# A change to a kernel

A Trainium2 kernel in raw Bass. Each change is traced through the code before it is run; then its result is given, and at the end why.

## The inputs

From the reference program:

~~~python
kernel_name = 'mk_gnn_resnorm_d1_gnn_r8_63f9d4'
_drawn_inputs = setup_inputs
def setup_inputs(seed: int=0):
    np.random.seed(seed)
    _w = jnp.asarray
    def _rec_inputs():
        import jax
        import jax.numpy as jnp
        _gk = jax.random.key(seed)
        x = -0.000202 + 1 * jax.random.normal(jax.random.fold_in(_gk, 1), (6250, 128), jnp.float32)
        src = jax.random.randint(jax.random.fold_in(_gk, 2), (100000,), 0, 6250, jnp.int32)
        dst = jax.random.randint(jax.random.fold_in(_gk, 3), (100000,), 0, 6250, jnp.int32)
        _o = jnp.argsort(dst, stable=True)
        src = src[_o]
        dst = dst[_o]
        edge_attr_128 = -8.16379e-05 + 0.999858 * jax.random.normal(jax.random.fold_in(_gk, 12), (100000, 128), jnp.float32)
        return (x, src, dst, edge_attr_128)
    x, src, dst, edge_attr_128 = _rec_inputs()
    def _L0_gnn_setup():
        import jax, jax.numpy as jnp
        import numpy as np
        N_NODES = 6250
        N_EDGES = 100000
        D_IN = 128
        N_HEADS = 8
        D_OUT = 16
        key = jax.random.key(seed)
        ks = jax.random.split(key, 10)
        HD = N_HEADS * D_OUT
        nfeat = jax.random.normal(ks[0], (N_NODES, D_IN), dtype=jnp.float32)
        efeat = jax.random.normal(ks[1], (N_EDGES, D_IN), dtype=jnp.float32)
        src = jax.random.randint(ks[2], (N_EDGES,), 0, N_NODES, dtype=jnp.int32)
        dst = jax.random.randint(ks[3], (N_EDGES,), 0, N_NODES, dtype=jnp.int32)
        W_fc = jax.random.normal(ks[4], (D_IN, HD), dtype=jnp.float32) * 0.05
        attn_l = jax.random.normal(ks[5], (N_HEADS, D_OUT), dtype=jnp.float32) * 0.05
        attn_r = jax.random.normal(ks[6], (N_HEADS, D_OUT), dtype=jnp.float32) * 0.05
        bias = jnp.zeros((HD,), dtype=jnp.float32)
        W_e = jax.random.normal(ks[7], (D_IN, HD), dtype=jnp.float32) * 0.05
        b_e = jnp.zeros((HD,), dtype=jnp.float32)
        return {'nfeat': nfeat, 'efeat': efeat, 'src': src, 'dst': dst, 'W_fc': W_fc, 'attn_l': attn_l, 'attn_r': attn_r, 'bias': bias, 'W_e': W_e, 'b_e': b_e}
    _L0_gnn_all = _L0_gnn_setup()
    _L0_gnn_in = {k: v for k, v in _L0_gnn_all.items() if k in ('W_fc', 'attn_l', 'attn_r', 'bias', 'W_e', 'b_e')}
    del _L0_gnn_all
    return {'x': x, 'src': src, 'dst': dst, 'edge_attr_128': edge_attr_128, 'L0_gnn_W_fc': _L0_gnn_in['W_fc'], 'L0_gnn_attn_l': _L0_gnn_in['attn_l'], 'L0_gnn_attn_r': _L0_gnn_in['attn_r'], 'L0_gnn_bias': _L0_gnn_in['bias'], 'L0_gnn_W_e': _L0_gnn_in['W_e'], 'L0_gnn_b_e': _L0_gnn_in['b_e']}
def setup_inputs(seed=0):
    import zlib
    import numpy as np
    out = dict(_drawn_inputs(seed))
    spreads = {'L0_gnn_bias': (0.0, 0.1), 'L0_gnn_b_e': (0.0, 0.1)}
    factors = {'L0_gnn_attn_l': 3.013, 'L0_gnn_attn_r': 8.0}
    for name, (base, spread) in spreads.items():
        noise = np.random.default_rng([zlib.crc32(name.encode()), seed]).standard_normal(out[name].shape)
        drawn = base * np.exp(spread * noise) if base else spread * noise
        out[name] = jnp.asarray(drawn.astype(out[name].dtype))
    for name, factor in factors.items():
        out[name] = (out[name] * factor).astype(out[name].dtype)
    return out
~~~

## The kernel

This version passes the check below. Parts that the changes do not touch are left out, as marked.

~~~python
import numpy as np
import concourse.bass as bass
from concourse import mybir
from contextlib import ExitStack
F32 = mybir.dt.float32
I32 = mybir.dt.int32
BF16 = mybir.dt.bfloat16
ENG = mybir.EngineType
ALU = mybir.AluOpType
ACT = mybir.ActivationFunctionType
AX = mybir.AxisListType
P = 128
BIG = float(2.0 ** 100)
# ... lines 14 to 16 left out
SLOPE = 0.2
def top(v):
    return v.bitcast(BF16)[..., 1::2]
class Chain:
    def __init__(self, eng, sem, base):
        self.eng, self.sem, self.base, self.n = eng, sem, base, 0
    def done(self, ins):
        ins.then_inc(self.sem, 1)
        self.n += 1
    def after(self):
        self.eng.wait_ge(self.sem, self.base + self.n)
def gat_layer(nc, x, src, dst, ef, w_fc, attn_l, attn_r, bias, w_e, b_e, out):
    N, D = x.shape
    H, DH = attn_l.shape
    EPAD = src.shape[0]
    ET = EPAD // P
    NT = -(-N // P)
    TAIL = N - (NT - 1) * P
    MC = 16
    COLS = ET + NT + (-(ET + NT)) % MC
    NM = COLS // MC
    NB = -(-COLS // P)
    CP = NB * P
    KD = NT
    RING = 3
    Q = 4
    QC = MC // Q
    ONE, HF, EX, ROW = D, D + 1, 2 * D + 1, 2 * D + 1 + H
    RS = ROW + 1
# ... lines 46 to 54 left out
    with ExitStack() as ctx:
        def sb(name, shape, dt=F32):
            return ctx.enter_context(nc.sbuf_tensor(name, shape, dt))
        def sem(name):
            return ctx.enter_context(nc.semaphore(name))
# ... lines 60 to 62 left out
        acc = sb("acc", [P, (NT + 1) * RS])
        rows = sb("rows", [P, RING, MC, RS])
        S = sb("S", [P, RING, MC, P])
        Sb = sb("Sb", [P, RING, MC, P], BF16)
        ST = sb("ST", [P, MC, P], BF16)
        er_tab = sb("er_tab", [P, (NT + 1) * H])
        er_rest = sb("er_rest", [P, 2, (NT + 1) * H])
        er3 = sb("er3", [P, (NT + 1) * 3 * H], BF16)
        ident_b = sb("ident_b", [P, P], BF16)
        ident = sb("ident", [P, P])
        iota_row = sb("iota_row", [P, P])
        ones_row = sb("ones_row", [1, P])
        dlocT = sb("dlocT", [P, CP])
        lastT = sb("lastT", [P, CP])
        startT = sb("startT", [P, CP])
        srcT = sb("srcT", [P, CP], I32)
# ... lines 79 to 86 stand in the diff
        start_rep = sb("start_rep", [P, MC, H])
        el_now = sb("el_now", [P, MC, H])
        startS = sb("startS", [P, P])
        runmax = sb("runmax", [P, P])
        V = sb("V", [P, MC, 3, H + 1])
        absent = sb("absent", [P, MC])
        muH = sb("muH", [P, H, MC])
        kf_rep = sb("kf_rep", [P, H, MC])
        kb_rep = sb("kb_rep", [P, H, MC])
        upmax = sb("upmax", [P, P])
        MH3 = sb("MH3", [P, 3, H, MC])
        MH = MH3[:, 0, :, :]
        carry = sb("carry", [P, H])
        m_old = sb("m_old", [P, H])
        fz = sb("fz", [P, 2, H])
        fl = sb("fl", [P, 2, H])
        fd = sb("fd", [P, H])
        fac = sb("fac", [P, H])
        erS = sb("erS", [P, P])
        zz = sb("zz", [P, 2, P])
        zl = sb("zl", [P, 2, P])
        zd = sb("zd", [P, P])
# ... lines 109 to 134 left out
        kmrow_b = acc[0:1, 3 * CP:4 * CP]
# ... lines 136 to 141 left out
        t_i = sb("t_i", [P, NB], I32)
        k_i = sb("k_i", [P, NB], I32)
# ... lines 144 to 146 left out
        ps_main = [ps_pair[:, 0:BANK], ps_pair[:, BANK:2 * BANK]]
        ps_st = [bank("ps_st0"), bank("ps_st1")]
        ps_x = bank("ps_x")
        ps_f = bank("ps_f")
        ps_e = bank("ps_e")
        ps_t = bank("ps_t")
        el_t, start_t = ps_x[:, 0:P], ps_x[:, P:2 * P]
        run_e, mu = ps_f[:, 0:P], ps_f[:, P:P + MC * (H + 1)]
        er_e, mx_e = ps_e[:, 0:P], ps_e[:, P:2 * P]
        s_id0, s_id, s_iota, s_one = sem("s_id0"), sem("s_id"), sem("s_iota"), sem("s_one")
        s_w, s_bias, s_first = sem("s_w"), sem("s_bias"), sem("s_first")
        s_wcat = sem("s_wcat")
        s_xz = sem("s_xz")
        s_x = [sem("s_x0"), sem("s_x1")]
        s_xt, s_xtc, s_hf, s_hfc = sem("s_xt"), sem("s_xtc"), sem("s_hf"), sem("s_hfc")
        s_er = sem("s_er")
        s_tab = [sem("s_tab0"), sem("s_tab1")]
        s_pre = sem("s_pre")
        s_stb, s_stbc = sem("s_stb"), sem("s_stbc")
        s_ti, s_dg, s_sg, s_tk, s_tkr = sem("s_ti"), sem("s_dg"), sem("s_sg"), sem("s_tk"), sem("s_tkr")
        s_cols = sem("s_cols")
        s_tt, s_ttc = sem("s_tt"), sem("s_ttc")
        s_kmr, s_km, s_kmc = sem("s_kmr"), sem("s_km"), sem("s_kmc")
        s_init = sem("s_init")
# ... lines 171 to 184 stand in the diff
        s_sq, s_var, s_std, s_rt = sem("s_sq"), sem("s_var"), sem("s_std"), sem("s_rt")
        block = ctx.enter_context(nc.Block())
        def fin(n):
            return flat[:, n * EB * D:(n + 1) * EB * D].rearrange("p (k d) -> p k d", d=D)
        x_f, hf_f, es_f, o_f, t_f = fin(0), fin(1), fin(2), fin(3), fin(4)
        esT_f = fin(5)
        sm = flat[:, 6 * EB * D:6 * EB * D + 128]
        def small(n):
# ... lines 193 to 201 stand in the diff
            sp.dma_start(w_sb[:, 0:D], w_fc[:, :]).then_inc(s_w, 16)
            sp.dma_start(attn_b[:, 0, :], attn_l.rearrange("h d -> (h d)").partition_broadcast(P)).then_inc(s_w, 16)
            sp.dma_start(attn_b[:, 1, :], attn_r.rearrange("h d -> (h d)").partition_broadcast(P)).then_inc(s_w, 16)
            sp.dma_start(first_i[:, 0:ET], dst.rearrange("(a t e) -> a t e", a=1, e=P)[:, :, 0]).then_inc(s_first, 16)
            def load_x(c, h):
                sp.dma_start(xin[:, h, :, :],
                             x[bass.ds(c * (XC * P), XC * P), :].rearrange("(k p) d -> p k d", p=P)).then_inc(s_x[h], 16)
            def store_table(c, h):
                sp.wait_ge(s_er, (c + 1) * 2)
                sp.dma_start(node_table[bass.ds(c * (XC * P), XC * P), :].rearrange("(k p) w -> p k w", p=P),
# ... lines 212 to 232 left out
            sp.dma_start(ktab[:, :], tk_dram[1:2, :]).then_inc(s_tkr, 16)
            sp.wait_ge(s_tkr, 32)
            sp.wait_ge(s_init, 1)
            def load_ef(m, r, first):
                ts = columns(ENG.SP, ttab, m, MC, ET - 1)
                for q in range(Q):
                    if not first:
                        sp.wait_ge(s_mm, (m - RING) * MC + (q + 1) * QC)
                    for c in range(q * QC, (q + 1) * QC):
                        sp.dma_start(rows[:, r, c, 0:D], ef[bass.ds(ts[c] * P, P), :]).then_inc(s_ef[r], 16)
# ... lines 243 to 247 left out
            def load_fin(b, whole):
                for buf, table in ((x_f, x), (hf_f, node_table)):
# ... lines 250 to 252 left out
                    else:
                        sp.dma_start(buf[:, 0:EB - 1, :], table[b * EB * P:(NT - 1) * P, 0:D]
                                     .rearrange("(k p) d -> p k d", p=P)).then_inc(s_lx, 16)
                        sp.dma_start(buf[0:TAIL, EB - 1, :], table[(NT - 1) * P:N, 0:D]).then_inc(s_lx, 16)
            sp.wait_ge(s_fl, COLS + 1)
# ... lines 258 to 273 left out
        def _(pool):
            nc.gpsimd.memset(ident[:, :], 0.0).then_inc(s_id0, 1)
# ... lines 276 to 280 left out
            nc.gpsimd.iota(tile_i[:, :], [[1, CP]], base=0, channel_multiplier=0).then_inc(s_iota, 1)
            nc.gpsimd.iota(sid_i[:, :], [[P, NB]], base=0, channel_multiplier=1).then_inc(s_iota, 1)
            pool.wait_ge(s_ti, 1)
            for b in range(NB):
                for table, into, s in ((dst, dcol_i, s_dg), (src, scol_i, s_sg)):
                    nc.gpsimd.indirect_dma_start(
                        out=into[:, b, :], out_offset=None, in_=table.rearrange("(t e) -> t e", e=P),
                        in_offset=bass.IndirectOffsetOnAxis(ap=t_i[:, b:b + 1], axis=0)).then_inc(s, 16)
# ... lines 289 to 292 left out
            def gather(m, r, first):
                for q in range(Q):
                    if not first:
                        pool.wait_ge(s_mm, (m - RING) * MC + (q + 1) * QC)
                        pool.sem_inc(s_tick, 1)
                    if q == 0:
                        nc.gpsimd.tensor_copy(src_now[:, r, :], srcT[:, bass.ds(m * MC, MC)]).then_inc(s_idx, 1)
                        pool.wait_ge(s_idx, m + 1)
                        pool.sem_inc(s_tick, 1)
                    for c in range(q * QC, (q + 1) * QC):
                        nc.gpsimd.indirect_dma_start(
                            out=rows[:, r, c, HF:ROW], out_offset=None, in_=node_table[:, :],
                            in_offset=bass.IndirectOffsetOnAxis(ap=src_now[:, r, c:c + 1], axis=0)).then_inc(s_g[r], 16)
# ... lines 306 to 311 left out
        def _(pe):
# ... lines 313 to 315 left out
            def project(c, h, tiles):
                for a in range(tiles):
                    last = nc.tensor.transpose(ps_st[h][:, a * P:(a + 1) * P], xin[:, h, a, :], ident[:, :])
                    last.then_inc(s_xt, 1)
# ... lines 320 to 337 left out
            for b in range(NB):
                for table in (dloc, lastc, startc, scol):
                    if n >= 1:
                        pe.wait_ge(s_ttc, n)
                    nc.tensor.transpose(ps_t[:, 0:P], table[:, b, :], ident[:, :]).then_inc(s_tt, 1)
# ... lines 343 to 353 left out
            def exact(o, one_hot, parts):
                for s, part in enumerate(parts):
                    last = nc.tensor.matmul(o, one_hot, part, start=s == 0, stop=s == 2)
                return last
            def prepare(m, r):
                pe.wait_ge(s_S, m + 1)
                for h in range(2):
                    pe.wait_ge(s_st, m * 2 + h + 1)
                    for a in range(MC // 2):
                        last = nc.tensor.transpose(ps_st[h][:, :].bitcast(BF16)[:, a * P:(a + 1) * P],
                                                   Sb[:, r, h * (MC // 2) + a, :], ident_b[:, :])
                    last.then_inc(s_stp, 1)
                pe.wait_ge(s_st, m * 2 + 4)
                pe.wait_ge(s_ers, m + 1)
                pe.wait_ge(s_ern, m * MC + MC)
                for c in range(MC):
# ... lines 370 to 417 stand in the diff
                                             skip_group_check=True)
                            o = ps_main[0][:, 0:ROW]
                        else:
                            o = ps_pair[:, bass.ds(banks[c] * BANK, ROW)]
# ... lines 422 to 438 stand in the diff
                for a in range(EB):
                    nc.tensor.transpose(ps_st[a // 4][:, (a % 4) * P:(a % 4 + 1) * P], es_f[:, a, :],
                                        ident[:, :]).then_inc(s_est, 1)
                pe.wait_ge(s_estc, 2 * b + 2)
                for a in range(EB):
                    nc.tensor.matmul(ps_main[a // 4][:, (a % 4) * P:(a % 4 + 1) * P], esT_f[:, a, :], we_sb[:, :],
                                     start=True, stop=True).then_inc(s_he, 1)
            with pe.Fori(0, NEB) as b:
                edge_part(b)
        @block.scalar
        def _(act):
            def table_rows(c, h, tiles):
                act.wait_ge(s_xt, c * XC + tiles)
                nc.scalar.activation(xT[:, h, 0:tiles, :].rearrange("p k d -> p (k d)"),
                                     ps_st[h][:, 0:tiles * P], ACT.Copy).then_inc(s_xtc, 1)
# ... lines 454 to 458 left out
            for b in range(NB):
                for table in (dlocT, lastT, startT, srcT):
                    act.wait_ge(s_tt, n + 1)
                    nc.scalar.activation(table[:, b * P:(b + 1) * P], ps_t[:, 0:P], ACT.Copy).then_inc(s_ttc, 1)
                    n += 1
            half = CP // 2
            for a in range(3):
                for j in range(2):
                    n = a * 2 + j
                    act.wait_ge(s_km, n + 1)
                    nc.scalar.activation(kmask[:, a, j * half:(j + 1) * half], ps_main[n % 2][:, 0:half],
                                         ACT.Copy).then_inc(s_kmc, 1)
# ... lines 471 to 482 stand in the diff
            def stage_er(m):
# ... lines 484 to 516 stand in the diff
                    nc.scalar.activation(esT_f[:, 4 * a:4 * a + tiles, :].rearrange("p k d -> p (k d)"),
                                         ps_st[a][:, 0:tiles * P], ACT.Copy).then_inc(s_estc, 1)
                act.wait_ge(s_sq, b + 1)
                nc.scalar.activation(t_f[:, :, :], o_f[:, :, :], ACT.Square).then_inc(s_var, 1)
                act.wait_ge(s_std, b + 1)
                nc.scalar.activation(small(7), small(6), ACT.Sqrt).then_inc(s_rt, 1)
            with act.Fori(0, NEB) as b:
                last_stage(b)
        @block.vector
        def _(dve):
            pre = Chain(dve, s_pre, 0)
# ... lines 528 to 532 left out
            nc.vector.tensor_reduce(w_sb[:, D:WC].rearrange("p (a h) -> p a h", h=H),
                                    wa[:, :, :].rearrange("p a (h d) -> p a h d", d=DH),
                                    AX.X, ALU.add).then_inc(s_wcat, 1)
# ... lines 536 to 540 left out
            nc.vector.tensor_tensor(first_s[:, 0:ET], first_i[:, 0:ET], tile_i[:, 0:ET], ALU.add).then_inc(s_stb, 1)
# ... lines 542 to 544 left out
            def results(c, h, tiles):
                for g in range(-(-tiles // 2)):
# ... lines 547 to 550 left out
                    nc.vector.tensor_scalar(er_tab[:, bass.ds((c * XC + 2 * g) * H, k * H)]
                                            .rearrange("p (k h) -> p k h", h=H), v[:, :, TW:WC], 1.0, None,
                                            ALU.mult).then_inc(s_hfc, 1)
# ... lines 554 to 613 left out
            pre.done(nc.vector.tensor_scalar(kmrow[:, 2, 0:CP - 1], kmrow[:, 0, 1:CP], -BIG, None, ALU.mult))
# ... lines 615 to 617 left out
            by_macro = kmrow.rearrange("p a (m c) -> p a m c", c=MC)
            pre.done(nc.vector.memset(by_macro[:, 1, :, 0:1], -BIG))
            pre.done(nc.vector.memset(by_macro[:, 2, :, MC - 1:MC], -BIG))
            pre.after()
            dve.sem_inc(s_kmr, 1)
            k_mac = krow.rearrange("p (m c) -> p m c", c=MC)
            b_mac = kmrow_b.rearrange("p (m c) -> p m c", c=MC)
# ... lines 625 to 633 stand in the diff
            dve.wait_ge(s_tab[1], NXC // 2 * 16)
            pre.after()
            pre.done(nc.vector.memset(acc[:, :], 0.0))
            pre.done(nc.vector.memset(rows[:, :, :, ONE:ONE + 1], 1.0))
            pre.done(nc.vector.memset(carry[:, :], -BIG))
            pre.after()
            dve.sem_inc(s_init, 1)
            dve.sem_inc(s_fl, 1)
            dve.sem_inc(s_zd, 1)
            def masks(m):
                cols = bass.ds(m * MC, MC)
# ... lines 645 to 652 stand in the diff
                                        dlocT[:, cols].unsqueeze(2).to_broadcast([P, MC, P]),
                                        ALU.is_equal).then_inc(s_S, 1)
            def add_in(m, ks):
                def add(k, bank_):
                    a = acc[:, bass.ds(k * RS, ROW)]
                    return nc.vector.tensor_tensor(a, a, ps_main[bank_][:, 0:ROW], ALU.add)
                with dve.If(ks[MC - 1] - ks[0] < 2):
                    dve.wait_ge(s_mm, m * MC + MC)
                    add(ks[0], 0).then_inc(s_fl, MC // 2)
                    dve.wait_ge(s_fl, m * MC + (MC // 2 + 1))
                    add(ks[MC - 1], 1).then_inc(s_fl, MC // 2)
                with dve.Else():
                    for c in range(MC):
# ... lines 666 to 766 stand in the diff
                return v.unsqueeze(2).to_broadcast([P, EB, D])
            def batch(b, loaded):
                ep = Chain(dve, s_ep, b * EP)
                A = acc[:, bass.ds(b * (EB * RS), EB * RS)].rearrange("p (k w) -> p k w", w=RS)
                cnt = A[:, :, ONE:ONE + 1].rearrange("p k o -> p (k o)")
                ep.done(nc.vector.tensor_scalar(den_f, A[:, :, EX:ROW], DEN_FLOOR, None, ALU.max))
                ep.done(nc.vector.tensor_scalar(small(0), cnt, 1.0, None, ALU.max))
                ep.done(nc.vector.tensor_scalar(small(1), cnt, 1.0, None, ALU.add))
# ... lines 775 to 780 left out
                nc.vector.tensor_tensor(es_f, A[:, :, 0:D], rows_of(small(3)), ALU.mult).then_inc(s_es, 1)
# ... lines 782 to 803 left out
                nc.vector.tensor_tensor(o_f, o_f, rows_of(small(8)), ALU.add).then_inc(s_sq, 1)
# ... lines 805 to 807 left out
                nc.vector.tensor_scalar(small(6), small(5), 1.0 / D, LN_EPS, ALU.mult, ALU.add).then_inc(s_std, 1)
# ... lines 809 to 812 left out
                nc.vector.tensor_tensor(o_f, o_f, rows_of(small(8)), ALU.mult).then_inc(s_o, 1)
# ... lines 814 to 838 left out
~~~

## The check

Each version is built for the chip and then run in the instruction-level simulator with its race detector on. The run must end, and the outputs must be finite and agree with the reference within bounds. A version can fail by a data race, a semaphore race, a deadlock, NaN or inf, wrong values, a read of memory that it has not written, or a refusal by the build. The simulator fills memory that was never written with NaN and refuses most reads of bytes that still belong to an earlier tile.

## Change 1, to the kernel above

~~~diff
--- before.py
+++ after.py
@@ -79,8 +79,7 @@
         kmask = sb("kmask", [P, 3, CP])
         ktab = sb("ktab", [1, CP], I32)
         ttab = sb("ttab", [1, CP], I32)
-        btab = sb("btab", [1, CP], I32)
-        wtab = sb("wtab", [1, CP], I32)
+        btab = sb("btab", [1, CP // MC * (MC + 1)], I32)
         zeros_b = sb("zeros_b", [P, P], BF16)
         er_now = sb("er_now", [P, MC, 3 * H], BF16)
         src_now = sb("src_now", [P, RING, MC], I32)
@@ -171,14 +170,14 @@
         s_idx, s_tick = sem("s_idx"), sem("s_tick")
         s_g = [sem(f"s_g{r}") for r in range(RING)]
         s_ef = [sem(f"s_ef{r}") for r in range(RING)]
-        s_prep, s_S, s_Sf = sem("s_prep"), sem("s_S"), sem("s_Sf")
+        s_prep, s_srep, s_S, s_Sf = sem("s_prep"), sem("s_srep"), sem("s_S"), sem("s_Sf")
         s_stp, s_st = sem("s_stp"), sem("s_st")
         s_ere, s_ers = sem("s_ere"), sem("s_ers")
         s_elc, s_ern = sem("s_elc"), sem("s_ern")
         s_elt, s_starts, s_run, s_rune = sem("s_elt"), sem("s_starts"), sem("s_run"), sem("s_rune")
         s_V, s_mu, s_MH, s_mxe = sem("s_V"), sem("s_mu"), sem("s_MH"), sem("s_mxe")
         s_fd, s_fac, s_zd, s_ex, s_prod = sem("s_fd"), sem("s_fac"), sem("s_zd"), sem("s_ex"), sem("s_prod")
-        s_soft = sem("s_soft")
+        s_soft, s_parts = sem("s_soft"), sem("s_parts")
         s_mm, s_fl = sem("s_mm"), sem("s_fl")
         s_lx, s_ep = sem("s_lx"), sem("s_ep")
         s_es, s_est, s_estc, s_he, s_o, s_out = sem("s_es"), sem("s_est"), sem("s_estc"), sem("s_he"), sem("s_o"), sem("s_out")
@@ -193,9 +192,10 @@
             return sm[:, n * EB:(n + 1) * EB]
         den_f = flat[:, 6 * EB * D + 128:6 * EB * D + 128 + EB * H].rearrange("p (k h) -> p k h", h=H)
         rden_f = flat[:, 6 * EB * D + 256:6 * EB * D + 256 + EB * H].rearrange("p (k h) -> p k h", h=H)
-        def columns(engine, table, m, n, most):
-            return nc.values_load_multi_w_load_instructions(table[0:1, bass.ds(m * MC, n)], engines=(engine,),
+        def columns(engine, table, m, n, most, pitch=MC):
+            return nc.values_load_multi_w_load_instructions(table[0:1, bass.ds(m * pitch, n)], engines=(engine,),
                                                             min_val=0, max_val=most)[1]
+        LOOPS = (NM - 2) // RING
         G16 = MC * 16
         @block.sync
         def _(sp):
@@ -370,48 +370,15 @@
                     last = exact(er_e[:, c * H:(c + 1) * H], ST[:, c, :],
                                  [er_now[:, c, s * H:(s + 1) * H] for s in range(3)])
                 last.then_inc(s_ere, 1)
-            def slot(u, r, rm, round_m, chain, main):
-                if main:
-                    banks = columns(ENG.PE, btab, u - 1, MC, 1)
-                    wide = columns(ENG.PE, wtab, u - 1, 1, KD)[0]
-                if main:
-                    main_q(u - 1, rm, round_m, 0, banks, wide)
-                if chain:
-                    pe.wait_ge(s_prep, u * 3 + 3)
-                    nc.tensor.transpose(start_t, start_rep[:, :, :].rearrange("p c h -> p (c h)"), ident[:, :])
-                    pe.wait_ge(s_elc, u + 1)
-                    nc.tensor.transpose(el_t, el_now[:, :, :].rearrange("p c h -> p (c h)"), ident[:, :]).then_inc(s_elt, 1)
-                if main:
-                    main_q(u - 1, rm, round_m, 1, banks, wide)
-                if chain:
-                    pe.wait_ge(s_run, u + 1)
-                    nc.tensor.transpose(run_e, runmax[:, :], ident[:, :]).then_inc(s_rune, 1)
-                if main:
-                    main_q(u - 1, rm, round_m, 2, banks, wide)
-                if chain:
-                    pe.wait_ge(s_V, u + 1)
+            def sums(m, r, round_m):
+                banks = columns(ENG.PE, btab, m, MC + 1, 1, MC + 1)
+                pe.wait_ge(s_ef[r], round_m)
+                pe.wait_ge(s_Sf, m + 1)
+                pe.wait_ge(s_fl, m * MC + 1)
+                with pe.If(banks[MC] < 1):
                     for c in range(MC):
-                        last = exact(mu[:, c * (H + 1):(c + 1) * (H + 1)], Sb[:, r, c, :],
-                                     [top(V[:, c, s, :]) for s in range(3)])
-                    last.then_inc(s_mu, 1)
-                if main:
-                    main_q(u - 1, rm, round_m, 3, banks, wide)
-                if chain:
-                    pe.wait_ge(s_MH, u + 1)
-                    for c in range(MC):
-                        last = exact(mx_e[:, c * H:(c + 1) * H], ST[:, c, :],
-                                     [top(MH3[:, s, :, :])[:, :, c] for s in range(3)])
-                    last.then_inc(s_mxe, 1)
-                    prepare(u + 1, (r + 1) % RING)
-            def main_q(m, r, round_m, q, banks, wide):
-                if q == 0:
-                    pe.wait_ge(s_ef[r], round_m)
-                    pe.wait_ge(s_Sf, m + 1)
-                    pe.wait_ge(s_fl, m * MC + 1)
-                pe.wait_ge(s_prod, m * Q + q + 1)
-                cs = range(q * QC, (q + 1) * QC)
-                with pe.If(wide < 2):
-                    for c in cs:
+                        if c % QC == 0:
+                            pe.wait_ge(s_prod, m * Q + c // QC + 1)
                         if c == 0:
                             nc.tensor.matmul(ps_main[1][:, 0:ROW], zeros_b[:, :], Sb[:, r, 0:3, :]
                                              .rearrange("p c n -> p (c n)")[:, 0:ROW], start=True, stop=False,
@@ -422,17 +389,72 @@
                         nc.tensor.matmul(o, S[:, r, c, :], rows[:, r, c, 0:ROW], start=c == 0, stop=True,
                                          skip_group_check=True).then_inc(s_mm, 1)
                 with pe.Else():
-                    for c in cs:
+                    for c in range(MC):
+                        if c % QC == 0:
+                            pe.wait_ge(s_prod, m * Q + c // QC + 1)
                         if c > 0:
                             pe.wait_ge(s_fl, m * MC + (c + 1))
                         nc.tensor.matmul(ps_main[0][:, 0:ROW], S[:, r, c, :], rows[:, r, c, 0:ROW],
                                          start=True, stop=True, skip_group_check=True).then_inc(s_mm, 1)
-            prepare(0, 0)
-            slot(0, 0, None, None, True, False)
-            with pe.Fori(0, (NM - 1) // RING) as i:
+            def turn_el(m):
+                pe.wait_ge(s_srep, m + 1)
+                nc.tensor.transpose(start_t, start_rep[:, :, :].rearrange("p c h -> p (c h)"), ident[:, :])
+                pe.wait_ge(s_elc, m + 1)
+                nc.tensor.transpose(el_t, el_now[:, :, :].rearrange("p c h -> p (c h)"), ident[:, :]).then_inc(s_elt, 1)
+            def turn_runs(m):
+                pe.wait_ge(s_run, m + 1)
+                nc.tensor.transpose(run_e, runmax[:, :], ident[:, :]).then_inc(s_rune, 1)
+            def turn_S(m, r):
+                pe.wait_ge(s_S, m + 1)
+                for h in range(2):
+                    pe.wait_ge(s_st, m * 2 + h + 1)
+                    for a in range(MC // 2):
+                        last = nc.tensor.transpose(ps_st[h][:, :].bitcast(BF16)[:, a * P:(a + 1) * P],
+                                                   Sb[:, r, h * (MC // 2) + a, :], ident_b[:, :])
+                    last.then_inc(s_stp, 1)
+            def maxima_to_nodes(m, r):
+                pe.wait_ge(s_V, m + 1)
+                for c in range(MC):
+                    last = exact(mu[:, c * (H + 1):(c + 1) * (H + 1)], Sb[:, r, c, :],
+                                 [top(V[:, c, s, :]) for s in range(3)])
+                last.then_inc(s_mu, 1)
+            def er_to_edges(m):
+                pe.wait_ge(s_st, m * 2 + 4)
+                pe.wait_ge(s_ers, m + 1)
+                pe.wait_ge(s_ern, m * MC + MC)
+                for c in range(MC):
+                    last = exact(er_e[:, c * H:(c + 1) * H], ST[:, c, :],
+                                 [er_now[:, c, s * H:(s + 1) * H] for s in range(3)])
+                last.then_inc(s_ere, 1)
+            def maxima_to_edges(m):
+                pe.wait_ge(s_MH, m + 1)
+                for c in range(MC):
+                    last = exact(mx_e[:, c * H:(c + 1) * H], ST[:, c, :],
+                                 [top(MH3[:, s, :, :])[:, :, c] for s in range(3)])
+                last.then_inc(s_mxe, 1)
+            def slot(u, rn, rm, round_m, begin):
+                if rm is not None:
+                    sums(u - 1, rm, round_m)
+                if begin:
+                    turn_el(u + 1)
+                maxima_to_edges(u)
+                if begin:
+                    turn_runs(u + 1)
+                    turn_S(u + 1, rn)
+                    maxima_to_nodes(u + 1, rn)
+                    er_to_edges(u + 1)
+            turn_el(0)
+            turn_S(0, 0)
+            turn_runs(0)
+            maxima_to_nodes(0, 0)
+            er_to_edges(0)
+            slot(0, 1, None, None, True)
+            with pe.Fori(0, LOOPS) as i:
                 for j in range(RING):
-                    slot(i * RING + (1 + j), (1 + j) % RING, j, i * G16 + G16, True, True)
-            slot(NM, None, (NM - 1) % RING, ((NM - 1) // RING + 1) * G16, False, True)
+                    slot(i * RING + (1 + j), (2 + j) % RING, j, i * G16 + G16, True)
+            for u in range(LOOPS * RING + 1, NM):
+                slot(u, (u + 1) % RING, (u - 1) % RING, ((u - 1) // RING + 1) * G16, u + 1 < NM)
+            sums(NM - 1, (NM - 1) % RING, ((NM - 1) // RING + 1) * G16)
             pe.wait_ge(s_bias, 48)
             def edge_part(b):
                 pe.wait_ge(s_es, b + 1)
@@ -471,12 +493,13 @@
             act.wait_ge(s_init, 1)
             act.sem_inc(s_st, 2)
             act.sem_inc(s_ers, 1)
-            def prepare(m):
-                act.wait_ge(s_mxe, m + 1)
-                for h in range(2):
-                    act.wait_ge(s_stp, m * 2 + h + 1)
-                    nc.scalar.activation(ST[:, h * (MC // 2):(h + 1) * (MC // 2), :].rearrange("p c n -> p (c n)"),
-                                         ps_st[h][:, :].bitcast(BF16), ACT.Copy).then_inc(s_st, 1)
+            def place_ST(m, h):
+                if h == 0:
+                    act.wait_ge(s_mxe, m + 1)
+                act.wait_ge(s_stp, m * 2 + h + 1)
+                nc.scalar.activation(ST[:, h * (MC // 2):(h + 1) * (MC // 2), :].rearrange("p c n -> p (c n)"),
+                                     ps_st[h][:, :].bitcast(BF16), ACT.Copy).then_inc(s_st, 1)
+            def place_er(m):
                 act.wait_ge(s_ere, m + 1)
                 act.wait_ge(s_zd, m + 1)
                 nc.scalar.activation(erS[:, :], er_e, ACT.Copy).then_inc(s_ers, 1)
@@ -484,33 +507,45 @@
                 ks = columns(ENG.Activation, ktab, m, MC, KD)
                 for c in range(MC):
                     nc.scalar.activation(er_now[:, c, :], er3[:, bass.ds(ks[c] * (3 * H), 3 * H)], ACT.Copy).then_inc(s_ern, 1)
-            def softmax(m, r, round_g):
+            def take_el(m, r, round_g):
                 act.wait_ge(s_g[r], round_g)
                 nc.scalar.activation(el_now[:, :, :], rows[:, r, :, EX:ROW], ACT.Copy).then_inc(s_elc, 1)
                 act.wait_ge(s_elt, m + 1)
                 nc.scalar.activation(startS[:, :], start_t, ACT.Copy).then_inc(s_starts, 1)
-                act.wait_ge(s_fd, m + 1)
-                nc.scalar.activation(fac[:, :], fd[:, :], ACT.Exp).then_inc(s_fac, 1)
+            def weights(m, r):
                 act.wait_ge(s_zd, m + 2)
                 nc.scalar.activation(rows[:, r, :, EX:ROW], zd[:, :].rearrange("p (c h) -> p c h", h=H),
                                      ACT.Exp).then_inc(s_ex, 1)
             def widen(m, r):
                 act.wait_ge(s_S, m + 1)
                 nc.scalar.activation(S[:, r, :, :], Sb[:, r, :, :], ACT.Copy).then_inc(s_Sf, 1)
+            def slot(u, r, rn, round_n, begin):
+                if begin:
+                    stage_er(u + 1)
+                act.wait_ge(s_fd, u + 1)
+                nc.scalar.activation(fac[:, :], fd[:, :], ACT.Exp).then_inc(s_fac, 1)
+                if begin:
+                    take_el(u + 1, rn, round_n)
+                    place_ST(u + 1, 0)
+                weights(u, r)
+                if begin:
+                    place_ST(u + 1, 1)
+                    place_er(u + 1)
+                    widen(u + 1, rn)
             act.sem_inc(s_mxe, 1)
+            stage_er(0)
+            take_el(0, 0, G16)
+            place_ST(0, 0)
+            place_ST(0, 1)
+            place_er(0)
             widen(0, 0)
-            stage_er(0)
-            prepare(0)
-            softmax(0, 0, G16)
-            widen(1, 1)
-            stage_er(1)
-            prepare(1)
-            with act.Fori(0, (NM - 1) // RING) as i:
+            slot(0, 0, 1, G16, True)
+            with act.Fori(0, LOOPS) as i:
                 for j in range(RING):
-                    softmax(i * RING + (1 + j), (1 + j) % RING, i * G16 + (1 + (1 + j) // RING) * G16)
-                    widen(i * RING + (2 + j), (2 + j) % RING)
-                    stage_er(i * RING + (2 + j))
-                    prepare(i * RING + (2 + j))
+                    slot(i * RING + (1 + j), (1 + j) % RING, (2 + j) % RING,
+                         i * G16 + (1 + (2 + j) // RING) * G16, True)
+            for u in range(LOOPS * RING + 1, NM):
+                slot(u, u % RING, (u + 1) % RING, ((u + 1) // RING + 1) * G16, u + 1 < NM)
             def last_stage(b):
                 for a, tiles in ((0, 4), (1, EB - 4)):
                     act.wait_ge(s_est, b * EB + (4 if a == 0 else EB))
@@ -625,9 +660,12 @@
             k_first = k_mac[:, :, 0:1].to_broadcast([1, CP // MC, MC])
             pre.done(nc.vector.tensor_tensor(b_mac, k_mac, k_first, ALU.subtract))
             pre.after()
-            pre.done(nc.vector.tensor_copy(wtab[:, :].rearrange("p (m c) -> p m c", c=MC),
-                                           b_mac[:, :, MC - 1:MC].to_broadcast([1, CP // MC, MC])))
-            pre.done(nc.vector.tensor_scalar(btab[:, :], kmrow_b, 1.0, None, ALU.min))
+            by_macro = btab[:, :].rearrange("p (m c) -> p m c", c=MC + 1)
+            pre.done(nc.vector.tensor_scalar(by_macro[:, :, 0:MC], b_mac, 1.0, None, ALU.min))
+            pre.after()
+            pre.done(nc.vector.tensor_scalar(b_mac[:, :, MC - 1:MC], b_mac[:, :, MC - 1:MC], -1.0, 0.0, ALU.add, ALU.max))
+            pre.after()
+            pre.done(nc.vector.tensor_scalar(by_macro[:, :, MC:MC + 1], b_mac[:, :, MC - 1:MC], 1.0, None, ALU.min))
             dve.wait_ge(s_ttc, 4 * NB)
             dve.wait_ge(s_kmc, 6)
             dve.wait_ge(s_tab[0], (NXC // 2 + 1) * 16)
@@ -645,8 +683,9 @@
                 for rep_, table in ((kf_rep, kmask[:, 1, cols]), (kb_rep, kmask[:, 2, cols])):
                     nc.vector.tensor_scalar(rep_[:, :, :], table.unsqueeze(1).to_broadcast([P, H, MC]), 1.0, None,
                                             ALU.mult).then_inc(s_prep, 1)
-                nc.vector.tensor_scalar(start_rep[:, :, :], startT[:, cols].unsqueeze(2).to_broadcast([P, MC, H]), 1.0,
-                                        None, ALU.mult).then_inc(s_prep, 1)
+            def starts(m):
+                nc.vector.tensor_scalar(start_rep[:, :, :], startT[:, bass.ds(m * MC, MC)].unsqueeze(2)
+                                        .to_broadcast([P, MC, H]), 1.0, None, ALU.mult).then_inc(s_srep, 1)
             def build(m, r):
                 cols = bass.ds(m * MC, MC)
                 nc.vector.tensor_tensor(Sb[:, r, :, :], iota_row[:, :].unsqueeze(1).to_broadcast([P, MC, P]),
@@ -666,101 +705,116 @@
                         dve.wait_ge(s_mm, m * MC + (c + 1))
                         dve.wait_ge(s_fl, m * MC + (c + 1))
                         add(ks[c], 0).then_inc(s_fl, 1)
-            SOFT = 20
-            def slot(u, r, chain, main):
-                ks = columns(ENG.DVE, ktab, u - 1, MC + 1, KD) if main and chain else \
-                    columns(ENG.DVE, ktab, u - (1 if main else 0), MC, KD)
-                k0 = ks[-1] if main else ks[0]
-                if chain:
-                    cols = bass.ds(u * MC, MC)
-                    soft = Chain(dve, s_soft, u * SOFT)
-                    dve.wait_ge(s_starts, u + 1)
-                    nc.vector.tensor_tensor_scan(runmax[:, :], startS[:, :], el_t, -BIG, ALU.add, ALU.max).then_inc(s_run, 1)
-                if chain:
-                    last = lastT[:, cols].unsqueeze(2)
-                    dve.wait_ge(s_rune, u + 1)
-                    soft.done(nc.vector.tensor_tensor(V[:, :, 0, 0:H], run_e.rearrange("p (c h) -> p c h", h=H),
-                                                      last.to_broadcast([P, MC, H]), ALU.mult))
-                    soft.done(nc.vector.tensor_scalar(V[:, :, 0, H:H + 1], last, 1.0, None, ALU.mult))
-                    soft.after()
-                    soft.done(nc.vector.tensor_tensor(V[:, :, 1, :], V[:, :, 0, :], top(V[:, :, 0, :]), ALU.subtract))
-                    soft.after()
-                    nc.vector.tensor_tensor(V[:, :, 2, :], V[:, :, 1, :], top(V[:, :, 1, :]), ALU.subtract).then_inc(s_V, 1)
-                    build(u + 1, (r + 1) % RING)
-                if chain:
-                    er_k0 = er_tab[:, bass.ds(k0 * H, H)]
-                    mu_v = mu.rearrange("p (c w) -> p c w", w=H + 1)
-                    dve.wait_ge(s_mu, u + 1)
-                    soft.done(nc.vector.tensor_scalar(absent[:, :], mu_v[:, :, H:H + 1].rearrange("p c o -> p (c o)"),
-                                                      BIG, -BIG, ALU.mult, ALU.add))
-                    soft.done(nc.vector.tensor_tensor(m_old[:, :], carry[:, :],
-                                                      kmask[:, 0, bass.ds(u * MC, 1)].to_broadcast([P, H]), ALU.add))
-                    soft.after()
-                    soft.done(nc.vector.tensor_tensor(muH[:, :, :].rearrange("p h c -> p c h"), mu_v[:, :, 0:H],
-                                                      absent[:, :].unsqueeze(2).to_broadcast([P, MC, H]), ALU.add))
-                    soft.after()
-                    soft.done(nc.vector.tensor_tensor(muH[:, :, 0], muH[:, :, 0], m_old[:, :], ALU.max))
-                    dve.wait_ge(s_prep, u * 3 + 3)
-                    soft.after()
-                    soft.done(nc.vector.tensor_tensor_scan(upmax[:, :], kf_rep[:, :, :].rearrange("p h c -> p (h c)"),
-                                                           muH[:, :, :].rearrange("p h c -> p (h c)"), -BIG,
-                                                           ALU.add, ALU.max))
-                    soft.after()
-                    soft.done(nc.vector.tensor_tensor_scan(MH.rearrange("p h c -> p (h c)")[:, ::-1],
-                                                           kb_rep[:, :, :].rearrange("p h c -> p (h c)")[:, ::-1],
-                                                           upmax[:, ::-1], -BIG, ALU.add, ALU.max))
-                    soft.after()
-                    soft.done(nc.vector.tensor_tensor(MH3[:, 1, :, :], MH, top(MH), ALU.subtract))
-                    soft.after()
-                    nc.vector.tensor_tensor(MH3[:, 2, :, :], MH3[:, 1, :, :], top(MH3[:, 1, :, :]),
-                                            ALU.subtract).then_inc(s_MH, 1)
-                    soft.done(nc.vector.tensor_copy(carry[:, :], MH[:, :, MC - 1]))
-                    soft.done(nc.vector.tensor_tensor(fz[:, 0, :], m_old[:, :], er_k0, ALU.add))
-                    soft.done(nc.vector.tensor_tensor(fz[:, 1, :], MH[:, :, 0], er_k0, ALU.add))
-                    soft.after()
-                    soft.done(nc.vector.scalar_tensor_tensor(out=fl[:, :, :], in0=fz[:, :, :], scalar=SLOPE, in1=fz[:, :, :],
-                                                             op0=ALU.mult, op1=ALU.max))
-                    soft.after()
-                    nc.vector.tensor_tensor(fd[:, :], fl[:, 0, :], fl[:, 1, :], ALU.subtract).then_inc(s_fd, 1)
+            def run_maxima(m):
+                dve.wait_ge(s_starts, m + 1)
+                nc.vector.tensor_tensor_scan(runmax[:, :], startS[:, :], el_t, -BIG, ALU.add, ALU.max).then_inc(s_run, 1)
+            PARTS = 3
+            SOFT = 17
+            def parts_of_maxima(m):
+                parts = Chain(dve, s_parts, m * PARTS)
+                last = lastT[:, bass.ds(m * MC, MC)].unsqueeze(2)
+                dve.wait_ge(s_rune, m + 1)
+                parts.done(nc.vector.tensor_tensor(V[:, :, 0, 0:H], run_e.rearrange("p (c h) -> p c h", h=H),
+                                                  last.to_broadcast([P, MC, H]), ALU.mult))
+                parts.done(nc.vector.tensor_scalar(V[:, :, 0, H:H + 1], last, 1.0, None, ALU.mult))
+                parts.after()
+                parts.done(nc.vector.tensor_tensor(V[:, :, 1, :], V[:, :, 0, :], top(V[:, :, 0, :]), ALU.subtract))
+                parts.after()
+                nc.vector.tensor_tensor(V[:, :, 2, :], V[:, :, 1, :], top(V[:, :, 1, :]), ALU.subtract).then_inc(s_V, 1)
+                assert parts.n == PARTS, parts.n
+            def slot(u, r, rnn, main, begin, ahead):
+                if main:
+                    ks = columns(ENG.DVE, ktab, u - 1, MC + 1, KD)
+                else:
+                    ks = columns(ENG.DVE, ktab, u, 1, KD)
+                k0 = ks[-1]
+                soft = Chain(dve, s_soft, u * SOFT)
+                er_k0 = er_tab[:, bass.ds(k0 * H, H)]
+                mu_v = mu.rearrange("p (c w) -> p c w", w=H + 1)
+                dve.wait_ge(s_mu, u + 1)
+                soft.done(nc.vector.tensor_scalar(absent[:, :], mu_v[:, :, H:H + 1].rearrange("p c o -> p (c o)"),
+                                                  BIG, -BIG, ALU.mult, ALU.add))
+                soft.done(nc.vector.tensor_tensor(m_old[:, :], carry[:, :],
+                                                  kmask[:, 0, bass.ds(u * MC, 1)].to_broadcast([P, H]), ALU.add))
+                soft.after()
+                soft.done(nc.vector.tensor_tensor(muH[:, :, :].rearrange("p h c -> p c h"), mu_v[:, :, 0:H],
+                                                  absent[:, :].unsqueeze(2).to_broadcast([P, MC, H]), ALU.add))
+                soft.after()
+                soft.done(nc.vector.tensor_tensor(muH[:, :, 0], muH[:, :, 0], m_old[:, :], ALU.max))
+                dve.wait_ge(s_prep, u * 2 + 2)
+                soft.after()
+                soft.done(nc.vector.tensor_tensor_scan(upmax[:, :], kf_rep[:, :, :].rearrange("p h c -> p (h c)"),
+                                                       muH[:, :, :].rearrange("p h c -> p (h c)"), -BIG,
+                                                       ALU.add, ALU.max))
+                soft.after()
+                soft.done(nc.vector.tensor_tensor_scan(MH.rearrange("p h c -> p (h c)")[:, ::-1],
+                                                       kb_rep[:, :, :].rearrange("p h c -> p (h c)")[:, ::-1],
+                                                       upmax[:, ::-1], -BIG, ALU.add, ALU.max))
+                soft.after()
+                soft.done(nc.vector.tensor_tensor(MH3[:, 1, :, :], MH, top(MH), ALU.subtract))
+                soft.after()
+                nc.vector.tensor_tensor(MH3[:, 2, :, :], MH3[:, 1, :, :], top(MH3[:, 1, :, :]),
+                                        ALU.subtract).then_inc(s_MH, 1)
+                soft.done(nc.vector.tensor_copy(carry[:, :], MH[:, :, MC - 1]))
+                soft.done(nc.vector.tensor_tensor(fz[:, 0, :], m_old[:, :], er_k0, ALU.add))
+                soft.done(nc.vector.tensor_tensor(fz[:, 1, :], MH[:, :, 0], er_k0, ALU.add))
+                soft.after()
+                soft.done(nc.vector.scalar_tensor_tensor(out=fl[:, :, :], in0=fz[:, :, :], scalar=SLOPE, in1=fz[:, :, :],
+                                                         op0=ALU.mult, op1=ALU.max))
+                soft.after()
+                nc.vector.tensor_tensor(fd[:, :], fl[:, 0, :], fl[:, 1, :], ALU.subtract).then_inc(s_fd, 1)
                 if main:
                     add_in(u - 1, ks)
-                if chain:
-                    dve.wait_ge(s_mxe, u + 2)
-                    dve.wait_ge(s_ers, u + 2)
-                    soft.done(nc.vector.tensor_tensor(zz[:, 0, :].rearrange("p (c h) -> p c h", h=H), rows[:, r, :, EX:ROW],
-                                                      erS[:, :].rearrange("p (c h) -> p c h", h=H), ALU.add))
-                    soft.done(nc.vector.tensor_tensor(zz[:, 1, :], mx_e, erS[:, :], ALU.add))
-                    soft.after()
-                    soft.done(nc.vector.scalar_tensor_tensor(out=zl[:, :, :], in0=zz[:, :, :], scalar=SLOPE, in1=zz[:, :, :],
-                                                             op0=ALU.mult, op1=ALU.max))
-                    soft.after()
-                    soft.done(nc.vector.tensor_tensor(zl[:, 0, :], zl[:, 0, :], zl[:, 1, :], ALU.subtract))
-                    soft.after()
-                    nc.vector.tensor_scalar(zd[:, :], zl[:, 0, :], 0.0, None, ALU.min).then_inc(s_zd, 1)
-                if chain:
+                if begin:
+                    run_maxima(u + 1)
+                dve.wait_ge(s_mxe, u + 2)
+                dve.wait_ge(s_ers, u + 2)
+                soft.done(nc.vector.tensor_tensor(zz[:, 0, :].rearrange("p (c h) -> p c h", h=H), rows[:, r, :, EX:ROW],
+                                                  erS[:, :].rearrange("p (c h) -> p c h", h=H), ALU.add))
+                soft.done(nc.vector.tensor_tensor(zz[:, 1, :], mx_e, erS[:, :], ALU.add))
+                soft.after()
+                soft.done(nc.vector.scalar_tensor_tensor(out=zl[:, :, :], in0=zz[:, :, :], scalar=SLOPE, in1=zz[:, :, :],
+                                                         op0=ALU.mult, op1=ALU.max))
+                soft.after()
+                soft.done(nc.vector.tensor_tensor(zl[:, 0, :], zl[:, 0, :], zl[:, 1, :], ALU.subtract))
+                soft.after()
+                nc.vector.tensor_scalar(zd[:, :], zl[:, 0, :], 0.0, None, ALU.min).then_inc(s_zd, 1)
+                if begin:
+                    parts_of_maxima(u + 1)
+                dve.wait_ge(s_fac, u + 1)
+                if main:
+                    dve.wait_ge(s_fl, u * MC + 1)
+                a = acc[:, bass.ds(k0 * RS + HF, D)].rearrange("p (h d) -> p h d", d=DH)
+                soft.done(nc.vector.tensor_tensor(a, a, fac[:, :].unsqueeze(2).to_broadcast([P, H, DH]), ALU.mult))
+                a = acc[:, bass.ds(k0 * RS + EX, H)]
+                soft.done(nc.vector.tensor_tensor(a, a, fac[:, :], ALU.mult))
+                dve.wait_ge(s_ex, u + 1)
+                soft.after()
+                for q in range(Q):
+                    cs = slice(q * QC, (q + 1) * QC)
+                    a = rows[:, r, cs, HF:EX].rearrange("p c (h d) -> p c h d", d=DH)
+                    nc.vector.tensor_tensor(a, a, rows[:, r, cs, EX:ROW].unsqueeze(3).to_broadcast([P, QC, H, DH]),
+                                            ALU.mult).then_inc(s_prod, 1)
+                assert soft.n == SOFT, soft.n
+                if begin:
                     masks(u + 1)
-                    dve.wait_ge(s_fac, u + 1)
-                    if main:
-                        dve.wait_ge(s_fl, u * MC + 1)
-                    a = acc[:, bass.ds(k0 * RS + HF, D)].rearrange("p (h d) -> p h d", d=DH)
-                    soft.done(nc.vector.tensor_tensor(a, a, fac[:, :].unsqueeze(2).to_broadcast([P, H, DH]), ALU.mult))
-                    a = acc[:, bass.ds(k0 * RS + EX, H)]
-                    soft.done(nc.vector.tensor_tensor(a, a, fac[:, :], ALU.mult))
-                    soft.after()
-                    dve.wait_ge(s_ex, u + 1)
-                    for q in range(Q):
-                        cs = slice(q * QC, (q + 1) * QC)
-                        a = rows[:, r, cs, HF:EX].rearrange("p c (h d) -> p c h d", d=DH)
-                        nc.vector.tensor_tensor(a, a, rows[:, r, cs, EX:ROW].unsqueeze(3).to_broadcast([P, QC, H, DH]),
-                                                ALU.mult).then_inc(s_prod, 1)
-                    assert soft.n == SOFT, soft.n
+                if ahead:
+                    build(u + 2, rnn)
+                    starts(u + 2)
             masks(0)
+            starts(0)
             build(0, 0)
-            slot(0, 0, True, False)
-            with dve.Fori(0, (NM - 1) // RING) as i:
+            run_maxima(0)
+            parts_of_maxima(0)
+            build(1, 1)
+            starts(1)
+            slot(0, 0, 2, False, True, True)
+            with dve.Fori(0, LOOPS) as i:
                 for j in range(RING):
-                    slot(i * RING + (1 + j), (1 + j) % RING, True, True)
-            slot(NM, None, False, True)
+                    slot(i * RING + (1 + j), (1 + j) % RING, j % RING, True, True, True)
+            for u in range(LOOPS * RING + 1, NM):
+                slot(u, u % RING, (u + 2) % RING, True, u + 1 < NM, u + 2 < NM)
+            add_in(NM - 1, columns(ENG.DVE, ktab, NM - 1, MC, KD))
             dve.wait_ge(s_fl, COLS + 1)
             EP = 20
             def rows_of(v):
~~~

### Trace

1. Hunks in order.
 - SBUF: `wtab` goes; `btab` becomes `[1, CP // MC * (MC + 1)]`.
 - Semaphores: `s_srep` and `s_parts` are added.
 - `columns` gains `pitch`; `LOOPS = (NM - 2) // RING`.
 - PE: `slot`/`main_q` become `sums`, `turn_el`, `turn_runs`, `turn_S`, `maxima_to_nodes`, `er_to_edges`, `maxima_to_edges`, with an unrolled tail. Banks: `ps_main`, `ps_x`, `ps_f`, `ps_e`, `ps_st`.
 - ACT: `prepare`/`softmax` become `place_ST`, `place_er`, `take_el`, `weights`, in a new `slot`.
 - DVE preamble: `btab` is filled by three operations.
 - DVE masks: `starts` is split off, so `s_prep` counts 2 per macro.
 - DVE loop: `run_maxima` and `parts_of_maxima` run one macro ahead, `build`/`starts` two; `SOFT` is 17.

2. Sizes. With EPAD taken as 100096 (padding line not printed), ET=782, NT=49, COLS=832, NM=52, CP=896. LOOPS=16 covers u=1..48; the tail runs u=49, 50, 51. `btab` has 56*17=952 entries. The last PE load starts at 51*17=867 and ends at 884, inside. DVE at u=51 reads `ktab` 800..816, inside 896. SBUF shrinks.

3. Does `banks[MC] < 1` still mean width below 2? The last column becomes max(w-1,0), then min 1: w=0,1 give 0; w=2 gives 1. The old test was `wide < 2`. The first read of `b_mac` is separated from the in-place write by `pre.after()`, and the final read likewise. The `acc` memset follows another `pre.after()`. PE first loads `btab` in slot 1, after it has met `s_MH`, which DVE raises long after the preamble. Rebinding `by_macro` comes after its old uses. Closed.

4. Counts. `soft.done` occurs 4 times through `muH[:, :, 0]`, then upmax, MH, MH3 (7), carry, two fz, fl (11), two zz, zl, zl (15), two acc products (17): SOFT agrees. `parts.done` is 3. `s_prep` reaches 2 after `masks(0)` and `u*2+2` is waited. Rings: in the loop `sums(3i+j)` uses ring j, round i+1; `take_el(3i+2+j)` uses `(2+j)%3`, round i+1+(2+j)//3. Both fit.

5. Can the prologue deadlock? PE `turn_el(0)` needs `s_srep` 1 from `starts(0)` and `s_elc` 1 from `take_el(0)`. DVE `run_maxima(0)` needs `s_starts` 1, which follows `s_elt`. `turn_S(0)` uses the initial `s_st` 2; `place_ST(0,0)` has the initial `s_mxe` 1; `place_er(0)` has the initial `s_zd` 1. Then `turn_el(1)` needs `starts(1)`, issued before DVE `slot(0)`, and ACT's `take_el(1)`, which needs `s_fd` 1, which needs `s_mu` 1. No cycle.

6. Middle trip u. DVE reaches `add_in(u-1)` after `s_mu`; PE is in `sums(u-1)`, whose products came from DVE slot u-1. DVE `run_maxima(u+1)` needs `turn_el(u+1)`, right after `sums`. PE `turn_S(u+1)` needs only older `s_st`; ACT's `place_ST(u+1,0)` then passes, and `weights(u)` follows `s_zd` u+2. PE `maxima_to_nodes(u+1)` waits for `s_V`, issued after zd. `er_to_edges(u+1)` needs `place_ST(u+1,1)`, after `weights(u)`. It all advances.

7. Is Sb overwritten early by `build(u + 2, rnn)`? It reuses macro u-1's slot. `sums(u-1)` reads Sb in its zero matmul, but `add_in(u-1)` earlier in that DVE slot waits for `s_mm` (u-1)*16+16. ACT's `widen(u-1)` was met by PE through `s_Sf`. S in `widen(u+1)` is covered by `s_S` u+2, issued after `add_in(u-2)`.

8. Single buffers. `start_rep`: `starts(u+2)` follows DVE's wait on `s_starts` u+2, after both transposes. `runmax`: the previous transpose was met by `s_rune`. V: by `s_mu`. MH3: by `s_mxe`. `er_now`: `stage_er(u+1)` follows `place_er(u)`, which waited for `s_ere`. `startS` and `el_now`: the `s_run`/`s_V`/`s_mu` chain precedes `s_fd`. ST: `place_ST(m,0)` waits for `s_mxe` m+1, the count after macro m-1.

9. Banks `ps_x` and `ps_f`. `turn_el(u+1)` follows PE's own wait on `s_run` u+1, so el_t and start_t of u were read. `turn_runs(u+1)` needs `s_run` u+2, issued after DVE's mu reads had been waited on. `mu` is written after `s_V`, which follows `parts.after()` on the run_e read. Both are ordered.

10. Bank `ps_e` holds `er_e` and `mx_e`. DVE reads mx_e of u before `s_zd` u+2; `weights(u)` waits for that, `place_ST(u+1,1)` follows, and only then may PE write er_e of u+1. That direction holds.

11. The other direction: may PE write mx_e of u while ACT copies er_e of u in `place_er(u)`? PE never waits for that copy's own `s_ers` first. In the loop, `turn_el(u + 1)` stands before `maxima_to_edges(u)` and waits for `s_elc` u+2. ACT issues that in `take_el(u+1)`, behind `place_er(u)`; the Trainium skill's PSUM page calls the ScalarE queue strict FIFO. The order is thus indirect, through `turn_el`.

12. At u=51, `begin` is false, so `turn_el` is skipped. PE runs `er_to_edges(51)` (`s_ere` 52), `sums(50)`, then `maxima_to_edges(51)`. Its waits: `s_ef[2]` 4352, from `load_ef(50)`, which needs `s_mm` of macro 47, older; `s_Sf` 51, from `widen(50)`, older; `s_fl` 801, from `add_in(49)`; `s_prod` up to 204, from DVE slot 50, which needs `s_ex` 51 from `weights(50)`, still before `place_er(51)`; `s_MH` 52, from DVE slot 51, before that slot waits for `s_ers` 53. The else branch adds `s_fl` from `add_in(50)`, again before that wait. None follows `place_er(51)`.

13. So `nc.scalar.activation(erS[:, :], er_e, ACT.Copy)` for macro 51 and the matmuls into `mx_e` touch one bank, all quadrants, with no ordering edge. The bytes differ, yet the Trainium skill's PSUM page says disjoint columns of a bank still collide and that guarding must be by bank and quadrant. The old slot had the `s_elc` wait for the same macro before its mx_e matmuls, last macro included.

14. How close in time? When `s_ere` reaches 52, ACT is already past `weights(50)`, so its copy starts at once, while PE must first finish 16 matmuls of 265 fp32 columns. Actual overlap is improbable; the fault shows only if the detector judges by ordering and at bank grain.

15. Remaining: erS is guarded by `s_zd`, zd by `s_ex`, fac by `s_fd`, and the acc rescale by `s_fl` u*16+1. The final `add_in(51)` follows slot 51's acc products through `soft.after()`. The unrolled tail loads more registers; reuse is the builder's matter and is not shown.

16. Weighing: values, counts and progress all hold. The only fault found is the unordered bank pair in `ps_e` at u=51, with wide timing slack. The forecast is a data race reported on that bank, with a pass nearly as likely.

Verdict before the run: it fails with a data race (chance of passing: 47 in 100).

### Result

The version failed with a data race.

~~~text
PsumBankConflict: PSUM bank conflict (core 0): PE WRITE(ps_e) and the earlier Activation READ(ps_e) both use PSUM bank 6, partitions 0-31, and nothing orders them: the earlier instruction is Activation instruction #1292 and engine PE is only synchronized with Activation instructions through #1291.
Prior Instruction I-8411 : ACT Activation wait:S[s_zd]>=52 out=[dt.float32@erS_set:[[128, 128], [1, 128]]] in=[dt.float32@ps_e_set:[[512, 128], [1, 128]], 0, 1, 0] func=ActivationFunctionType.Copy  update:S[s_ers]++1
Current Instruction I-5950 :  PE Matmult wait:S[s_MH]>=52 out=[dt.float32@ps_e_set+128:[[512, 128], [1, 8]]] in=[dt.bfloat16@MH3_set+1:[[768, 128], [32, 8]], dt.bfloat16@ST_set:[[2048, 128], [1, 128]]] start_tensor_calc=True stop_tensor_calc=False tile_size=(128, 128) tile_position=(0, 0) 
~~~

## Trying a fix

Steps 11 to 13 found this. The READ, waiting s_zd>=52, is `place_er(51)`'s copy of `er_e`; the WRITE, waiting s_MH>=52, is `maxima_to_edges(51)`'s first `mx_e` matmul. Both use `ps_e`, bank 6. The copy raises `s_ers` to 53; PE needs that wait.

~~~diff
--- before.py
+++ after.py
@@ -429,4 +429,5 @@
             def maxima_to_edges(m):
                 pe.wait_ge(s_MH, m + 1)
+                pe.wait_ge(s_ers, m + 2)
                 for c in range(MC):
                     last = exact(mx_e[:, c * H:(c + 1) * H], ST[:, c, :],
~~~

`s_ers` starts at 1, so m + 2 counts the copy of macro m itself, in the loop and the tail alike. No cycle arises: that copy needs `er_to_edges(m)` and `s_zd` m + 1, both due before this point. The next increment needs a later `s_ere`, so the wait has no semaphore race. The main risk is a fault in the final sums or the epilogue, which the stopped run may have hidden. Chance of passing: 88 in 100.

The patched version passed the check.

The pass confirms that the added wait orders the pair and that the final sums and epilogue hold under this check; the patched version was not run on a chip. It cures the fault. Up to u=50 `turn_el(u + 1)` already implied this order, so only u=51 gains an edge; there it gives up overlapping the `er_e` copy with the `mx_e` matmuls. The same wait in `slot`, taken where `begin` is false, would serve too.

## Why change 1 failed

The rule, in the message and the Trainium skill's PSUM page alike, is that two engines need ordering per bank and quadrant; disjoint columns do not help.

Before the change, the former `slot` waited for `s_elc` of the same macro, which followed `prepare` on ACT, before its `mx_e` matmuls, the last macro included.

On a chip an actual overlap would be a hardware error, but PE first runs 16 matmuls of `sums(50)`, so whether it happens is not run.

The trace in hindsight. The forecast was right. Step 12 decided it by running u=51 without `turn_el`; step 13 named the exact pair. Step 6 is too narrow: "needs only older `s_st`" omits `pe.wait_ge(s_S, m + 1)`; for `turn_S(u+1)` that is `s_S` u+2, from `build(u+1)` issued in slot u-1, so progress still holds. Step 2 took EPAD as 100096 without its line; the 52 in both waits of the message agrees with NM=52. Step 14's doubt is settled: the detector judges by ordering and by bank, whatever the timing slack. Recounted and correct: `SOFT` 17, `PARTS` 3, 952 entries, `s_fl` 801, `s_prod` 204. The patched version's pass bears out step 16's view that counts, values and progress held.

To carry over. When a software pipeline is reshaped, run the last trip with its skipped stages removed, and check whether a wait inside a skipped stage was the only order between two engines on one PSUM bank.
